# A change to a kernel

A Trainium2 kernel in raw Bass. Each change is traced through the code before it is run; then its result is given, and at the end why.

## The inputs

From the reference program:

~~~python
kernel_name = 'mk_sandwich_d2_jaxref_r4_3179f4'
~~~

The reference program's inputs, by name, type and shape:

~~~text
L0_attn_x: float32 [2, 1024, 1024]
L0_attn_Win: float32 [128, 1024]
L0_attn_bin: float32 [128]
L0_attn_ln1_w: float32 [4, 128]
L0_attn_ln1_b: float32 [4, 128]
L0_attn_phz_re: float32 [4, 128]
L0_attn_phz_im: float32 [4, 128]
L0_attn_lc_re: float32 [4, 128]
L0_attn_lc_im: float32 [4, 128]
L0_attn_sc_lin: float32 [4, 128]
L0_attn_ln2_w: float32 [4, 128]
L0_attn_ln2_b: float32 [4, 128]
L0_attn_W1: float32 [4, 512, 128]
L0_attn_b1: float32 [4, 512]
L0_attn_W2: float32 [4, 128, 512]
L0_attn_b2: float32 [4, 128]
L0_attn_lnl_w: float32 [128]
L0_attn_lnl_b: float32 [128]
L0_attn_Wout: float32 [1024, 128]
L0_attn_bout: float32 [1024]
L0_ffn_w1q: float32 [2752, 256]
L0_ffn_a1: float32 [2, 1024]
L0_ffn_b1: float32 [2752, 2]
L0_ffn_w3q: float32 [2752, 256]
L0_ffn_a3: float32 [2, 1024]
L0_ffn_b3: float32 [2752, 2]
L0_ffn_w2q: float32 [1024, 688]
L0_ffn_a2: float32 [2, 2752]
L0_ffn_b2: float32 [1024, 2]
L1_attn_Wq: float32 [1024, 1024]
L1_attn_Wkv: float32 [1024, 512]
L1_attn_Wo: float32 [1024, 1024]
L1_attn_bo: float32 [1024]
L1_ffn_W_org: float32 [1024, 1024]
L1_ffn_lora_down: float32 [8, 1024, 64]
L1_ffn_lora_up: float32 [8, 64, 1024]
L1_ffn_lora_keys: float32 [8, 128]
L1_ffn_Wq: float32 [128, 1024]
~~~

## The kernel

This version passes the check below. Parts that the changes do not touch are left out, as marked.

~~~python
from contextlib import ExitStack
import numpy as np
import concourse.bass as bass
from concourse import mybir
F32 = mybir.dt.float32
F32R = mybir.dt.float32r
ACT = mybir.ActivationFunctionType
ALU = mybir.AluOpType
AX = mybir.AxisListType.X
MUL, ADD, SUB = ALU.mult, ALU.add, ALU.subtract
NT = 16
D = 1024
# ... lines 13 to 37 left out
    def wait(self, n=None):
        self.e.wait_ge(self.s, self.n if n is None else n)
class K:
    def __init__(self, nc, ctx, io, out):
# ... lines 42 to 46 left out
        self.ones = self.cst[:, 256:384]
# ... lines 48 to 68 left out
    def bank(self, b, n=1):
# ... lines 70 to 168 left out
def load_bias(e, own, bias, ones, buf, loaded, sig):
    own(e.memset(bias[:, :].bitcast(F32), 0.0))
    own(e.memset(ones[:, :].bitcast(F32), 1.0))
# ... lines 172 to 177 left out
class StageA:
    def __init__(self, k, x_src, x_dst, xn_dst):
        self.k, self.x_src = k, x_src
        nc = k.nc
        with ExitStack() as ctx:
# ... lines 183 to 194 left out
            self.hid.append(sb("hid2", [128, 4, 512]))
# ... lines 196 to 203 left out
            self.hid.append(sb("hid3", [128, 4, 512]))
# ... lines 205 to 238 left out
    def plan(self):
# ... lines 240 to 253 left out
        for t in range(NT):
# ... lines 255 to 260 left out
            before = t - (2 if t < 8 else 1)
            add("pe", 1.8, ("tr", t), ("xn", t), ("xl", before) if before >= 0 else None, ("h0", 6) if t == 14 else None)
# ... lines 263 to 274 left out
        before = "phase", 1
        for level in range(7):
            add("dve", (2.1, 2.1, 2.1, 2.1, 2.4, 2.8, 3.5)[level], ("tabs", level), before)
            before = "tabs", level
        for level, l in ((7, 0), (7, 2), (8, 0), (8, 2), (9, 0), (9, 1), (9, 2), (9, 3)):
            add("act", {7: 1.6, 8: 2.0, 9: 1.4}[level], ("tabu", level, l), before)
            before = "tab", level, l
            add("dve", {7: 1.5, 8: 1.9, 9: 1.5}[level] + (.9 if l == 2 and level < 9 else 0), before, ("tabu", level, l))
# ... lines 283 to 303 left out
        for t in range(1, NT):
            for name in ("ld", "stats", "rs", "nm", "xn", "tr", "xh", "xl"):
                steps[name, t][2].append((name, t - 1))
        for g in range(1, 8):
            for name in ("win", "h0"):
                steps[name, g][2].append((name, g - 1))
        for t in range(NT):
            q, before = t // 4, self.out_before(t)
# ... lines 312 to 317 left out
            add("pe", 2.2, ("out", t), ("affine", q, 8), ("bias", 0), ("y", before) if before is not None else None)
# ... lines 319 to 327 left out
            if t:
                for name in ("out", "yst", "yrs", "ynm", "y", "add_", "xst", "xrs", "xnm", "xn_", "stx", "stn"):
                    steps[name, t][2].append((name, t - 1))
        layers = "affine", 3, 8
        for c in range(6):
            over = [("affine", q, 8) for q in OVER[c]]
            add("act", 2.0, ("b_whi", c), ("b_whi", c - 1) if c else None, *over)
            for half in range(2):
                i = 2 * c + half
# ... lines 337 to 374 left out
        for key, (_, _, after) in steps.items():
            for a in after:
                needed[a].append(key)
        left = {key: len(needed[key]) for key in steps}
        ends = [key for key in steps if not left[key]]
        while ends:
            key = ends.pop()
            way[key] = steps[key][1] + .15 + max(map(to_end, needed[key]), default=0) + hurry.get(key, 0)
            for a in steps[key][2]:
                left[a] -= 1
                if not left[a]:
                    ends.append(a)
# ... lines 387 to 391 left out
        while ready:
            first = min(max(at, free.get(steps[key][0], 0.0)) for key, at in ready.items())
            key = max((key for key, at in ready.items() if max(at, free.get(steps[key][0], 0.0)) <= first + .1), key=to_end)
# ... lines 395 to 398 left out
            self.order[engine].append(key)
# ... lines 400 to 495 left out
    def pe_out(self, e, t):
        k, T, q, c, before = self.k, self.tail, t // 4, 128 * (t % 4), self.out_before(t)
# ... lines 498 to 502 left out
        if before is not None:
            e.wait_ge(*k.y_yn(T.T + before + 1))
# ... lines 505 to 845 left out
class StageB:
    def __init__(self, k, first, x_src, xn_src, x_dst, xn_dst):
        self.k, self.first, self.xn_src = k, first, xn_src
        self.then = None
        nc = k.nc
        with ExitStack() as ctx:
# ... lines 852 to 869 left out
            self.prod.append(sb("pr1", [128, 460]))
# ... lines 871 to 918 left out
    def pe_trans(self, e, t, hf):
        k, o = self.k, self.k.bank(5)
        if hf == 0:
# ... lines 922 to 924 left out
            else:
                first = self.first.tail
                e.wait_ge(*k.y_yn(first.T + 13))
# ... lines 928 to 933 left out
    def pe_fold(self, e, t):
# ... lines 935 to 938 left out
        for c in range(8):
            g = c % 4
            m = e.matmul(o[32 * g:32 * g + 32, 0:128], self.a13[:, c, :], self.xT[:, c, :], start=c < 4, stop=c >= 4,
                         skip_group_check=True)
# ... lines 943 to 949 left out
    def pe_up(self, e, t, c):
# ... lines 951 to 953 left out
        if t == 0:
# ... lines 955 to 957 left out
            if c < 2:
                e.wait_ge(*k.y_yn(self.first.tail.T + 14 + c))
# ... lines 960 to 1028 left out
    def act_whi(self, e, c):
        cols = slice(4 * C0[c], 4 * C0[c] + 4 * NS[c])
        e.wait_ge(*self.ldc(6))
        e.wait_ge(*self.first.affine(max(self.first.nth["affine", q, 8] for q in OVER[c])))
        e.copy(self.w13h[:, cols], self.w13[:, cols]).then_inc(self.whi_s.s, 1)
    def act_bhi(self, e, i):
        cols = slice(920 * i, min(920 * i + 920, FH))
        e.wait_ge(*self.ldb(1))
        if i == 0:
            a = self.first
# ... lines 1039 to 1042 left out
    def act_w2hi(self, e, i):
        e.wait_ge(*self.ld2(6))
        T = self.first.tail
# ... lines 1046 to 1106 left out
    def act(self, e):
        T, y = self.tail, self.k.bank(6, 2)
        for t in range(1, NT):
            for c in range(6):
# ... lines 1111 to 1126 left out
                if t == 1 and c == 5:
                    first = self.first.tail
                    for u in (12, 13):
                        e.wait_ge(*self.k.sty[u % first.ny](first.stores(u)))
# ... lines 1131 to 1141 left out
    def wlo(self, e, i):
        c, half = i // 2, i % 2
        a = 4 * C0[c] + 2 * NS[c] * half
# ... lines 1145 to 1274 left out
        e.tensor_tensor(self.gf[:, c, 0:m], self.g2[:, 0:m], self.g2[:, m:2 * m], ADD).then_inc(self.gf_s.s, 1)
    def first_pool(self, e, name, i):
        if name == "b_wlo":
            self.wlo(e, i).then_inc(self.wlop_s.s, 1)
        elif name == "b_xsum":
            self.pool_xsum(e, i)
        else:
            self.pool_gf(e, 0, i)
    def pool(self, e):
        T = self.tail
        for t in range(1, NT):
            for c in range(6):
                if c == 5:
                    T.pool_y(e, t - 1)
                if t + 1 < NT and c == 3:
                    self.pool_xsum(e, t + 1)
                self.pool_gf(e, t, c)
                if t > 1 and c == 3:
                    T.pool_x(e, t - 2)
                if t == 1 and c < 3:
                    self.w2lo(e, 2 * c)
        T.pool_x(e, 14)
        T.pool_y(e, 15)
        T.pool_x(e, 15)
ROUNDS = [(kt, max(128 * kt, 512 * half), 512 * half + 512) for half in range(2) for kt in range(4 * half + 4)]
MAXES = [(t, s, min(128 * t + 128, s + 512)) for t in range(8) for s in range(0, 128 * t + 128, 512)]
SCALE = float(1.0 / 32 ** 0.5)
SLOTS = [(r, g) for r in range(12) for g in range(4)]
HEADS = (0, 2, 4, 6, 1, 3, 5, 7)
LEAD = 12
def q_slots(first, step0, second, step1):
    return [first + step0 * n for n in range(8)] + [second + step1 * n for n in range(8)]
def q_job(o):
    return o, q_slots(48 * o - 112, 2, 48 * o - 94, 2), (48 * o - 95, 48 * o - 73)
JOBS = [("K0", None, None), ("K1", None, None), (0, None, None), (1, None, None), (2, None, None)]
JOBS += [q_job(3), q_job(4), q_job(5), (6, q_slots(172, 2, 188, 2), (194, 204)),
         ("K2", q_slots(208, 1, 218, 1), (217, 227)), (7, q_slots(231, 1, 241, 1), (242, 260)), q_job(8), q_job(9), q_job(10),
         ("K3", q_slots(405, 1, 415, 1), (414, 424)), (11, q_slots(428, 1, 438, 2), (437, 453)), q_job(12), q_job(13),
         q_job(14), q_job(15)]
JOB = {job[0]: n for n, job in enumerate(JOBS)}
RELOAD = [239 + 2 * n for n in range(4)] + [255 + 2 * n for n in range(4)] + [263 + 3 * n for n in range(8)]
WO = [642, 676, 683, 690]
WO_DVE = [728, 730, 732, 734]
# ... lines 1318 to 1323 stand in the diff
        self.k, self.before, self.xn_src = k, before, xn_src
        nc = k.nc
        with ExitStack() as ctx:
            def sb(name, shape, dt=F32):
                return ctx.enter_context(nc.sbuf_tensor("c_" + name, shape, dt))
            self.Q4, self.K4 = sb("Q4", [128, 12, 1024], F32R), sb("K4", [128, 8, 1024], F32R)
            with ExitStack() as early:
                self.x1l = early.enter_context(nc.sbuf_tensor("c_x1l", [128, 4, 1024], F32R))
                xin = [early.enter_context(nc.sbuf_tensor(f"c_xin{i}", [128, 1024], F32)) for i in range(2)]
            self.P = sb("P", [128, 3, 4, 512])
            self.raw = sb("raw", [128, 8, 128])
            self.V = sb("V", [128, 8, 2, 8, 32])
            with ExitStack() as late:
                wo7, _, wo5, wo6 = (late.enter_context(nc.sbuf_tensor(f"c_wo{c}", [128, n], F32))
                                    for c, n in ((7, 1024), (4, 512), (5, 1024), (6, 1024)))
            self.wo_raw = [self.raw[:, :, :].rearrange("p c n -> p (c n)")] * 5 + [wo5[:, :], wo6[:, :], wo7[:, :]]
            self.qh, self.ql = sb("qh", [128, 2, 512], F32R), sb("ql", [128, 512], F32R)
            self.wh, self.wl = sb("wh", [128, 8, 128], F32R), sb("wl", [128, 8, 128], F32R)
            self.mT = [sb(f"mT{i}", [32, 128], F32R) for i in range(2)]
            self.cH, self.cS = sb("cH", [128, 1024]), sb("cS", [128, 1024])
            with ExitStack() as early:
                self.wh2, self.wl2 = (early.enter_context(nc.sbuf_tensor(f"c_w{i}2", [128, 8, 128], F32R)) for i in "hl")
            self.S = sb("S", [128, 4, 512])
            self.xth, self.xtl = sb("xth", [128, 8, 1024], F32R), sb("xtl", [128, 8, 1024], F32R)
        self.then = None
        self.maskw = k.maskw
        self.mc = k.cmat[:, 0:64].rearrange("p (i g t) -> p i g t", i=2, g=4)
        self.rs = k.cmat[:, 64:80]
        self.xin = [xin[0][:, :], xin[1][:, :], self.cH[:, :], self.cS[:, :]]
        self.x1h, self.x1m = self.Q4[:, 0:8, :], self.Q4[:, 8:12, :]
        self.raws = {1: self.V[:, 6:8, :, :, :].rearrange("p a b g d -> p (a b g d)").rearrange("p (c n) -> p c n", c=8)}
        self.wvh = [self.K4[:, 4 * q, :].rearrange("p (c n) -> p c n", c=4) for q in range(2)]
        self.wvl = [self.K4[:, 4 * q + 2, :].rearrange("p (c n) -> p c n", c=4) for q in range(2)]
        self.x1_d = nc.dram_tensor("x1_d", (2, 128, 8, 1024), F32, kind="Internal").ap()
        (self.given_s, self.xtr_s, self.xhi_s, self.xlo_s, self.vmm_s, self.vcp_s, self.qmm_s, self.qhi_s, self.qlo_s,
         self.whi_s, self.wlo_s, self.amax_s, self.mx_s, self.mtr_s, self.mtc_s, self.score_s, self.exp_s, self.diag_s,
         self.pair_s, self.psum_s, self.pv_s, self.sum_s, self.evv_s, self.evs_s, self.rec_s, self.mul_s, self.wo_s) = k.sigs(
            "c_", "given xtr xhi xlo vmm vcp qmm qhi qlo whi wlo amax mx mtr mtc score exp diag pair psum pv sum evv evs rec mul wo")
        self.xld = [Sig(k, "c_x", 16, s, n) for s, n in ((before.ldc, 6), (before.ldb, 1), (before.lda, 1), (before.ld2, 6))]
        self.wld = [Sig(k, f"c_wld{i}", 16) for i in range(2)]
        self.placed, self.k4 = ([Sig(k, f"c_{n}{part}", 16) for part in range(2)] for n in ("placed", "k4"))
        self.mrow = [Sig(k, f"c_mrow{i}", 16) for i in range(2)]
        self.den, self.ctx = [Sig(k, f"c_den{i}", 16) for i in range(2)], [Sig(k, f"c_ctx{i}", 16) for i in range(2)]
        self.x1st, self.x1ld = Sig(k, "c_x1st", 16), [Sig(k, f"c_x1ld{i}", 16) for i in range(2)]
        self.wod = [Sig(k, "c_wod", 16, s, n) for s, n in zip(self.x1ld + self.k4, (8, 8, 48, 48))]
        self.tables()
    def tables(self):
        self.step_at, self.evac_at, self.place_at, self.split_at = {}, {}, {}, {}
        for n, (what, slots, place) in enumerate(JOBS):
            if slots:
                for q, S in enumerate(slots):
                    self.step_at[S] = (n, q)
                self.evac_at[slots[7] + 1], self.evac_at[slots[15] + 1] = (n, 0), (n, 1)
                self.place_at[place[0]], self.place_at[place[1]] = (n, 0), (n, 1)
                soon = n + 1 < len(JOBS) and JOBS[n + 1][1][0] < slots[15] + 8
                for q in range(4):
                    self.split_at.setdefault(slots[15] + 2 + q // (2 if soon else 1), []).append((n + 1, q))
        self.bank_of, self.held_by = {}, {}
        given, keeps = [None] * 3, []
        def turn(o, a):
            b = keeps.pop(0)
            self.bank_of[o, a], self.held_by[o, a] = (3, 4, 6)[b], given[b]
            given[b] = o, a
            return b
        keeps += range(3)
        for o, a in [(0, a) for a in range(48)] + [(0, 48)] + [(1, a) for a in range(LEAD)]:
            keeps.append(turn(o, a))
        for o in range(16):
            for s in range(48):
                A = 48 * o + s + 48 + LEAD
                if A < 768:
# ... lines 1395 to 1402 stand in the diff
                    keeps.append(kept)
                if o not in BY_ROUND and s == 20:
                    keeps.append(turn(o, 49))
        turn(16, 50)
    def turn_bank(self, o, a):
        return self.k.bank(self.bank_of[o, a])
    def weight(self, n):
        io = self.k.io
        if n < 2:
            return io["wv"][:, 128 * n:128 * n + 128]
        what = JOBS[n - 1][0]
        if n == 2 or what in ("K2", "K3"):
            b = 0 if n == 2 else 1
            return io["wk"][:, 128 * b:128 * b + 128]
        j = HEADS[what % 8]
        return io["wq"][:, 128 * j:128 * j + 128]
    @staticmethod
    def piece_of(n):
        return 2 if n < 2 else n + 1
    @staticmethod
    def pieces(n):
        return n + 1 if n < 7 else 4 * n - 17
    @staticmethod
    def job_bank(n, part):
        return 7 if JOBS[n][1] else 5 + 2 * part if n else 6 + part
    def w(self, n):
        return (self.wh2, self.wl2) if n in (3, 5) else (self.wh, self.wl)
    def low(self, n, part):
        return self.cH[:, 512:1024].bitcast(F32R) if 1 <= n < 5 and part else self.ql[:, :]
    def done(self, n, part):
        what = JOBS[n][0]
        if what in ("K0", "K1", "K2", "K3"):
            return self.k4[part](12 * int(what[1]) + 12)
# ... lines 1436 to 1443 stand in the diff
        if E % 2 == 0 and E // 2 in BY_ROUND:
            return self.pv_s(6 * E + 4)
        return self.sum_s(E + 1 - sum(2 * b <= E for b in BY_ROUND))
    def sp_w(self, e, n):
        if n < len(JOBS) + 1:
            if n > 1:
                e.wait_ge(*self.wlo_s(1 if n == 2 else self.pieces(n - 1)))
            e.dma_start(self.raws.get(n, self.raw[:, :, :]), self.weight(n).rearrange("(c p) n -> p c n", p=128)).then_inc(self.wld[n % 2].s, 16)
    def sp_wo(self, e, c):
        n = len(JOBS) + 1 + c
        if c < 5:
            e.wait_ge(*self.wlo_s(self.pieces(n - 1)))
        elif c < 7:
            e.wait_ge(*self.qmm_s(2 * len(JOBS)))
        else:
            for part in range(2):
                e.wait_ge(*self.done(len(JOBS) - 1, part))
        done = self.wld[n % 2] if c < 4 else self.wod[c - 4]
        e.dma_start(self.wo_raw[c], self.k.io["wo"][128 * c:128 * c + 128, :]).then_inc(done.s, 16)
    def sp_x(self, e, u):
        t = (u + 8) % 16
        if u >= 4:
            e.wait_ge(*self.xtr_s(u - 3))
        e.dma_start(self.xin[u % 4], self.xn_src[128 * t:128 * t + 128, :]).then_inc(self.xld[u % 4].s, 16)
    def sp_place(self, e, n, part):
        self.place(e, n, part, range(2) if self.shared(n) else range(4))
    def act_place(self, e, n, part):
        if self.shared(n):
            self.place(e, n, part, range(2, 4))
    @staticmethod
    def shared(n):
        return n < 4
    def place(self, e, n, part, heads):
        what = JOBS[n][0]
        c = slice(512 * part, 512 * part + 512)
        e.wait_ge(*self.qlo_s(2 * n + part + 1))
        if what in ("K0", "K1", "K2", "K3"):
            first = (1, 0, 0, 1)[int(what[1])]
            if what == "K1":
                e.wait_ge(*self.vmm_s(16))
            elif what != "K0":
                e.wait_ge(*self.score_s(192 if what == "K2" else 384))
                e.wait_ge(*self.amax_s(192 if what == "K2" else 384))
            for g in heads:
                j, s = 2 * g + first, slice(32 * g, 32 * g + 32)
# ... lines 1489 to 1532 left out
    FINISH = (8, 12, 20, 24, 42), (8, 12, 13, 16, 36)
    def finish_at(self, S, step):
        first, second = ((S - f[step]) // 48 if (S - f[step]) % 48 == at else -1 for f, at in zip(self.FINISH, (16, 0)))
        return 2 * first if first >= 0 else 2 * second - 1 if second > 0 else None
    def sp_first(self, e, i):
        B = self.before
# ... lines 1539 to 1555 left out
    def sp(self, e):
# ... lines 1557 to 1572 left out
        for o in range(16):
            for s in range(48):
                S = 48 * o + s
# ... lines 1576 to 1584 left out
                if S in WO_IN:
                    self.sp_wo(e, WO_IN.index(S))
# ... lines 1587 to 1596 left out
    def pe_x(self, e, u):
        k, bk = self.k, 2 * (u % 2)
        e.wait_ge(*self.xld[u % 4](u // 4 + 1))
        if u == 0:
            e.wait_ge(*self.before.gate_s(96))
# ... lines 1602 to 1626 left out
    def pe_job(self, e, n, q):
        what, slots, _ = JOBS[n]
        part, c = q // 8, q % 8
        if c == 0:
# ... lines 1631 to 1638 left out
            if n == 0:
                e.wait_ge(*self.k.y_yn(self.before.tail.T + 16))
# ... lines 1641 to 1651 left out
    def pe_turn(self, e, o, a):
        if self.held_by[o, a]:
            o2, a2 = self.held_by[o, a]
            if a2 >= 49:
                e.wait_ge(*self.evs_s(2 * o2 + (1 if a2 == 49 else 0)))
            else:
                e.wait_ge(*(self.mtc_s(o2 + 1) if a2 == 48 else self.mx_s(48 * o2 + a2 + 1)))
        return self.turn_bank(o, a)
    def pe_amax(self, e, o, a):
        g, (t, lo, hi) = a // 12, MAXES[a % 12]
        for part in range(2):
            if a == 0:
                e.wait_ge(*self.placed[part](12 * o + 12))
            if a == 0 and o in (0, 8, 12):
                e.wait_ge(*self.k4[part]({0: 24, 8: 36, 12: 48}[o]))
        bank = self.pe_turn(e, o, a)
        e.matmul(bank[:, 0:hi - lo], self.Q4[0:96, 4 * (o % 3) + g, 128 * t:128 * t + 128],
                 self.K4[0:96, HEADS[o % 8], lo:hi], start=True, stop=True).then_inc(self.amax_s.s, 1)
    def pe_mrow(self, e, o):
        e.wait_ge(*self.mx_s(48 * o + 48))
        bank = self.pe_turn(e, o, 48)
        e.transpose(bank[0:32, 0:128], self.mc[:, o % 2, :, :].rearrange("p g t -> p (g t)"), self.k.ident
                    ).then_inc(self.mtr_s.s, 1)
    def pe_score(self, e, o, r, g):
        kt, lo, hi = ROUNDS[r]
        i = 48 * o + 4 * r + g
        if r == 0 and g == 0:
            e.wait_ge(*self.mrow[o % 2](o // 2 + 1))
        if i == 0:
            e.wait_ge(*self.given_s(2))
        if i >= 3:
            e.wait_ge(*self.exp_s(i - 2))
        e.matmul(self.k.bank(i % 3)[:, 0:hi - lo], self.K4[0:97, HEADS[o % 8], 128 * kt:128 * kt + 128],
                 self.Q4[0:97, 4 * (o % 3) + g, lo:hi], start=True, stop=True).then_inc(self.score_s.s, 1)
    def pe_pv(self, e, o, r):
        k, (kt, lo, hi) = self.k, ROUNDS[r]
        half = lo // 512
        E = 2 * o + half
        e.wait_ge(*self.exp_s(48 * o + 4 * r + 4))
        if lo == 128 * kt:
            e.wait_ge(*self.diag_s(8 * o + kt + 1))
        if kt == 0 and E > 0:
            e.wait_ge(*self.evv_s(E))
        P = self.P[:, (12 * o + r) % 3, :, :]
        for g in range(4):
            m = e.matmul(k.bank(5)[32 * g:32 * g + 32, lo - 512 * half:512], self.V[:, kt, o // 8, HEADS[o % 8], :],
# ... lines 1698 to 1721 stand in the diff
        for u in range(18):
            if u < 16:
                self.pe_x(e, u)
            if u > 1:
                self.pe_v(e, u - 2)
            if u in (10, 11):
                for q in range(8):
                    self.pe_job(e, 0, 8 * (u - 10) + q)
        for n in (1, 2):
            for q in range(16):
                self.pe_job(e, n, q)
        ahead = [(0, a) for a in range(48)] + [(1, a) for a in range(LEAD)]
        for q in range(32):
            self.pe_job(e, 3 + q // 16, q % 16)
            for o, a in ahead[max(0, 60 * (q - 10) // 22):max(0, 60 * (q - 9) // 22)]:
                self.pe_amax(e, o, a)
                if a == 47:
                    self.pe_mrow(e, 0)
        for o in range(16):
            for s, (r, g) in enumerate(SLOTS):
                S = 48 * o + s
                self.pe_score(e, o, r, g)
                A = S + 48 + LEAD
                if A < 768:
                    self.pe_amax(e, A // 48, A % 48)
                if s == 38 and o < 15:
                    self.pe_mrow(e, o + 1)
                if S in self.step_at:
                    self.pe_job(e, *self.step_at[S])
                if g == 1 and S > 8:
                    self.pe_pv(e, *divmod(S // 4 - 2, 12))
                if s == 5 and o > 0:
                    self.pe_sum(e, 2 * o - 1)
                if s == 20 and o not in BY_ROUND:
                    self.pe_sum(e, 2 * o)
        self.pe_pv(e, 15, 10)
        self.pe_pv(e, 15, 11)
    def act_w(self, e, n):
        if n < len(JOBS) + 1:
            e.wait_ge(*self.wld[n % 2](n // 2 + 1))
            if n < 2:
                raw = self.raws.get(n, self.raw[:, :, :])
                for q in range(2):
# ... lines 1765 to 1781 left out
        cols = slice(128 * (u % 8), 128 * (u % 8) + 128)
        e.wait_ge(*self.xtr_s(u + 1))
        e.copy((self.x1h if u < 8 else self.xth)[:, :, cols], self.k.bank(2 * (u % 2), 2).rearrange("p (c n) -> p c n", c=8)
               ).then_inc(self.xhi_s.s, 1)
    def act_v(self, e, u):
        e.wait_ge(*self.vmm_s(u + 1))
        src = self.k.bank(4 + u % 2)[:, 0:256]
        e.copy(self.V[:, u % 8, :, (u // 8 + 1) % 2:8:2, :], src.rearrange("p (b g d) -> p b g d", b=2, g=4)
               ).then_inc(self.vcp_s.s, 1)
    def act_job(self, e, n, part):
        e.wait_ge(*self.qmm_s(2 * n + part + 1))
        if n > 0:
            e.wait_ge(*self.done(n - 1, part))
        e.copy(self.qh[:, part, :], self.k.bank(self.job_bank(n, part))).then_inc(self.qhi_s.s, 1)
    def act_mrow(self, e, o):
        e.wait_ge(*self.mtr_s(o + 1))
        if o >= 2:
            e.wait_ge(*self.mrow[o % 2](o // 2))
        e.copy(self.mT[o % 2][:, :], self.turn_bank(o, 48)[0:32, 0:128]).then_inc(self.mtc_s.s, 1)
    def act_x1(self, e, n):
        part, q, low = n // 8, n // 2 % 4, n % 2
        c = slice(512 * part, 512 * part + 512)
        e.wait_ge(*self.xlo_s(4 * part + 4))
        x = (self.x1m if q < 2 else self.x1l)[:, 2 * q % 4:2 * q % 4 + 2, c] if low else self.x1h[:, 2 * q:2 * q + 2, c]
        e.dma_start(self.x1_d[low, :, 2 * q:2 * q + 2, c], x.bitcast(F32)).then_inc(self.x1st.s, 16)
    def act_reload(self, e, n):
        part, q, low = n // 8, n // 2 % 4, n % 2
        c = slice(512 * part, 512 * part + 512)
        e.wait_ge(*self.qmm_s(2 * JOB[7] + part + 1))
        e.dma_start((self.xtl if low else self.xth)[:, 2 * q:2 * q + 2, c].bitcast(F32), self.x1_d[low, :, 2 * q:2 * q + 2, c]
                    ).then_inc(self.x1ld[part].s, 16)
    def act_exp(self, e, o, r, g):
        kt, lo, hi = ROUNDS[r]
        i, R = 48 * o + 4 * r + g, 12 * o + r
        e.wait_ge(*self.score_s(i + 1))
        if g == 0 and R >= 3:
            e.wait_ge(*self.pv_s(R - 2))
        if R >= 3:
            o3, r3 = divmod(R - 3, 12)
            if r3 == 0 and g % 2 == 0 and o3 not in BY_ROUND:
                e.wait_ge(*self.psum_s(self.adds(o3, 1, g // 2)))
            elif r3 in (2, 3) and g == 0 and o3 not in BY_ROUND:
                e.wait_ge(*self.psum_s(self.adds(o3, r3)))
            elif r3 in (4, 5):
# ... lines 1826 to 1832 stand in the diff
        c = slice(512 * (E % 2), 512 * (E % 2) + 512)
        if sums:
            e.wait_ge(*self.summed(E))
            if E >= 2:
                e.wait_ge(*self.mul_s(E - 1))
            e.copy(self.cS[:, c], self.turn_bank(*self.sum_turn(E))).then_inc(self.evs_s.s, 1)
            return
        e.wait_ge(*self.pv_s(12 * (E // 2) + (4, 12)[E % 2]))
        if E >= 2:
            e.wait_ge(*self.ctx[E % 2](E // 2))
        e.copy(self.cH[:, c], self.k.bank(5)).then_inc(self.evv_s.s, 1)
    def act(self, e):
        for u in range(19):
            if 1 < u < 16:
                self.act_x(e, u)
            if u in (6, 12):
                self.act_w(e, 2 if u == 6 else 3)
            if u >= 3:
                self.act_v(e, u - 3)
            if u in (12, 13):
                self.act_job(e, 0, u - 12)
            if u in (14, 15):
                self.act_place(e, 0, u - 14)
            if 6 <= u < 14:
                self.act_x1(e, 2 * u - 12)
                self.act_x1(e, 2 * u - 11)
        for n in range(1, 5):
            for part in range(2):
                self.act_job(e, n, part)
                self.act_place(e, n, part)
                if n == 4 and part == 0:
                    self.act_mrow(e, 0)
            if n < 4:
                self.act_w(e, n + 3)
        for o in range(16):
            for s, (r, g) in enumerate(SLOTS):
                S = 48 * o + s
                if s == 6 and o > 0:
                    self.act_evac(e, 2 * o - 1, 1)
                if s == 22:
                    self.act_evac(e, 2 * o, 1)
                self.act_exp(e, o, r, g)
                if s == 6 and o > 0:
# ... lines 1876 to 1882 left out
                for q in range(4):
                    if S - q in WO:
                        self.act_wo(e, WO.index(S - q), q)
                if S in RELOAD:
                    self.act_reload(e, RELOAD.index(S))
# ... lines 1888 to 1914 left out
    def dve_pair(self, e, o, g):
        e.wait_ge(*self.exp_s(48 * o + 21 + g))
        e.wait_ge(*self.summed(2 * o - (o in BY_ROUND)))
        a, b = (self.P[:, (12 * o + r) % 3, g, :] for r in (4, 5))
        e.tensor_tensor(self.S[:, g, :], a, b, ADD).then_inc(self.pair_s.s, 1)
    def dve_last(self, e, n, g):
        o, r = LAST[n]
        kt, lo, hi = ROUNDS[r]
        cols = slice(512 - hi + lo, 512)
        e.wait_ge(*self.exp_s(48 * o + 4 * r + g + 1))
        if lo == 128 * kt:
            e.wait_ge(*self.diag_s(8 * o + kt + 1))
        if (o, r) == (14, 7):
            e.wait_ge(*self.psum_s(self.adds(14, 6)))
        else:
            e.wait_ge(*(self.pair_s(60 + g + 1) if (o, r) == (15, 6) else self.dsum_s(n - 1, g)))
        e.tensor_tensor(self.S[:, g, cols], self.S[:, g, cols], self.P[:, (12 * o + r) % 3, g, 0:hi - lo], ADD
                        ).then_inc(self.psum_s.s, 1)
# ... lines 1933 to 1948 left out
    def dve_job(self, e, n, part):
        e.wait_ge(*self.qhi_s(2 * n + part + 1))
        before = [(0, 0)] if (n, part) == (0, 1) else [(0, 1)] if (n, part) == (1, 0) else \
            [(n - 1, part)] if 2 <= n < 5 or (n, part) == (5, 0) else [(n - 1 + part, 1 - part)] if n >= 5 else []
        for m in before:
# ... lines 1954 to 1956 left out
    def dve_amax(self, e, o, a):
        g, (t, lo, hi) = a // 12, MAXES[a % 12]
        n = hi - lo
        m, r = self.mc[:, o % 2, g, t:t + 1], self.turn_bank(o, a)[:, 0:n]
# ... lines 1961 to 1963 left out
        if hi < 128 * t + 128:
            e.tensor_reduce(m, r, AX, ALU.max).then_inc(self.mx_s.s, 1)
            return
        if lo > 0:
            e.wait_ge(*self.mx_s(48 * o + a))
        e.tensor_tensor_reduce(out=r, in0=r, in1=self.maskw[:, 512 - n:512], scale=1.0, scalar=m if lo > 0 else -3.0e38,
# ... lines 1970 to 1973 left out
    def dve(self, e):
        k = self.k
        for u in range(16):
            if u > 1:
                self.dve_x(e, u)
            if u == 4:
                e.wait_ge(*k.x_xn(self.before.tail.xn(15)))
# ... lines 1981 to 1997 left out
        for o in range(16):
            for s in range(48):
                S = 48 * o + s
# ... lines 2001 to 2008 left out
                    if n + 1 not in POOL_W.values():
                        self.low_w4(e, n + 1, q)
                for q in range(4):
                    if S - q in WO:
                        self.dve_wo(e, WO.index(S - q), q)
                E = self.finish_at(S, 2)
                if E is not None:
                    self.dve_rec(e, E)
                for n in {708: [0], 712: [1], 716: [2], 720: [3], 724: [4], 747: [5], 751: [6], 757: [7], 761: [8]}.get(S, ()):
                    for g in range(4):
                        self.dve_last(e, n, g)
                if S in WO_DVE:
                    self.dve_wo8(e, 4 + WO_DVE.index(S))
                if S == 738:
                    self.then.first_dve(e)
        for n in (9, 10):
            for g in range(4):
                self.dve_last(e, n, g)
    def pool_mul(self, e, E):
        c = slice(512 * (E % 2), 512 * (E % 2) + 512)
        e.wait_ge(*self.den[E % 2](7 * (E // 2) + 7))
        e.tensor_tensor(self.cH[:, c], self.cH[:, c], self.cS[:, c], MUL).then_inc(self.mul_s.s, 1)
    def pool(self, e):
        S = self.S
        e.wait_ge(*self.k.x_rs(self.before.tail.xn(15)))
        e.memset(self.K4[96:97, 1:8:2, :].bitcast(F32), -1.0).then_inc(self.given_s.s, 1)
        e.wait_ge(*self.vmm_s(16))
        e.memset(self.K4[96:97, 0:8:2, :].bitcast(F32), -1.0).then_inc(self.given_s.s, 1)
        for o in range(16):
            for r, (kt, lo, hi) in enumerate(ROUNDS):
                P, n = self.P[:, (12 * o + r) % 3, :, :], hi - lo
                if r == 6 and (o, r) not in LAST:
                    e.wait_ge(*self.pair_s(4 * o + 4))
                    e.wait_ge(*self.exp_s(48 * o + 4 * r + 2))
                    e.tensor_tensor(S[:, 0:2, :], S[:, 0:2, :], P[:, 0:2, :], ADD)
                    e.wait_ge(*self.exp_s(48 * o + 4 * r + 4))
                    e.tensor_tensor(S[:, 2:4, :], S[:, 2:4, :], P[:, 2:4, :], ADD).then_inc(self.psum_s.s, 1)
                    continue
                e.wait_ge(*self.exp_s(48 * o + 4 * r + 4))
                if lo == 128 * kt:
                    e.affine_select(out=P[:, :, 0:128], in_=P[:, :, 0:128], compare_op=ALU.is_ge, fill=0.0, base=0,
                                    pattern=[[0, 4], [1, 128]], channel_multiplier=-1).then_inc(self.diag_s.s, 1)
                if (o, r) in POOL_W:
                    for q in range(4):
# ... lines 2053 to 2059 stand in the diff
                if r == 1:
                    if o > 0:
                        e.wait_ge(*self.summed(2 * o - 1))
                    for gs in (slice(0, 2), slice(2, 4)):
                        P0 = self.P[:, 12 * o % 3, gs, :]
# ... lines 2065 to 2071 stand in the diff
CHUNKS = CHUNKS + [(u + 8, end) for u, end in CHUNKS]
COEFS = [(9, 0), (9, 1), (10, 0), (10, 1), (17, 0), (17, 1), (18, 0), (18, 1)]
class StageD:
    def __init__(self, k, first, before, x_src, x_mid, xn_mid, x_dst):
        self.k, self.before, self.xn_mid, self.x_mid = k, before, xn_mid, x_mid
        nc = k.nc
        with ExitStack() as ctx:
            def sb(name, shape, dt=F32):
                return ctx.enter_context(nc.sbuf_tensor("d_" + name, shape, dt))
            self.acc, self.wqT = sb("acc", [128, 1024]), sb("wqT", [128, 8, 128])
            x1, x2 = sb("x1", [128, 1024]), sb("x2", [128, 1024])
            self.inr = [sb(f"in{i}", [128, 1024]) for i in range(2)]
            self.xh, self.xl = sb("xh", [128, 8, 128], F32R), sb("xl", [128, 8, 128], F32R)
            self.bo, self.one = sb("bo", [128, 1024], F32R), sb("one", [128, 128], F32R)
            self.org = sb("org", [128, 1024])
            self.xr = [sb("x0", [128, 1024]), x1, x2]
            self.keyT, self.sm = sb("keyT", [128, 8]), sb("sm", [128, 2, 64])
            y0 = sb("y0", [128, 1024])
            w0 = sb("wh0", [128, 8, 1024], F32R), sb("wl0", [128, 8, 1024], F32R)
            self.dn, self.up = sb("dn", [128, 4, 1024]), sb("up", [128, 4, 1024])
            self.yr = [y0] + [sb(f"y{i}", [128, 1024]) for i in (1, 2)]
            sb("pad", [128, 504])
            sb("wh1", [128, 8, 1024], F32R), sb("wl1", [128, 8, 1024], F32R)
            self.wo = before.xth, before.xtl
            self.W = [w0, self.wo]
        self.ldi = [Sig(k, f"d_ldi{i}", 16) for i in range(2)]
        self.ldb, self.ldd, self.ldo, self.ldu = (Sig(k, "d_ld" + n, 16) for n in "bdou")
        self.bias, self.whi, self.wlo, self.xhi, self.xlo, self.out, self.sums, self.acc_s = k.sigs(
            "d_", "bias whi wlo xhi xlo out sums acc")
        self.cd, self.cp, self.ca, self.ups, self.eff, self.sum, self.tr = (
            Sig(k, "d", 1, s, NT) for s in (first.var, first.rs, first.nm, first.xn, first.tr, first.xh, first.xl))
        xs, ys = [x[:, :] for x in self.xr], [y[:, :] for y in self.yr]
        self.T = Tail(k, xs, ys, x_src, x_mid, xn_mid), Tail(k, xs, ys, x_mid, x_dst, None)
    def tail(self, u):
        return self.T[u // NT], u % NT
    def sp_in(self, e, u):
        k, src = self.k, u % NT * 128
        if u >= NT + 2:
            e.wait_ge(*self.tr(u - NT - 1))
        elif u >= 2:
            e.wait_ge(*self.xlo(2 * u - 2))
        if u < NT:
            e.dma_start(self.inr[u % 2][:, :].rearrange("p (c n) -> p c n", c=8),
                        k.ctxT.rearrange("(c p) n -> p c n", p=128)[:, :, src:src + 128]).then_inc(self.ldi[u % 2].s, 16)
# ... lines 2116 to 2119 left out
    def sp_x(self, e, u):
        k, (T, t) = self.k, self.tail(u)
        if NT <= u < NT + 3:
            first, last = self.T[0], NT - 3 + (t - 1) % 3
            e.wait_ge(*k.stx[t](first.places(last)))
            e.wait_ge(*k.x_xn(first.xn(last)))
        if u >= NT:
            first = self.T[0]
            e.wait_ge(*k.stx[t % 3](first.places(t)))
# ... lines 2129 to 2133 left out
    def sp_first(self, e):
        C = self.before
# ... lines 2136 to 2143 left out
    def sp_second(self, e):
        C = self.before
# ... lines 2146 to 2150 left out
    def sp(self, e):
        k, io = self.k, self.k.io
        for u in range(2 * NT + 1):
# ... lines 2154 to 2162 left out
            if (u, 0) in CHUNKS:
                self.sp_org(e, CHUNKS.index((u, 0)))
# ... lines 2165 to 2167 left out
            if (u, 1) in CHUNKS[1:]:
                self.sp_org(e, CHUNKS.index((u, 1)))
# ... lines 2170 to 2187 left out
    def pe_out(self, e, u, half):
        k, (T, t) = self.k, self.tail(u)
        wh, wl = self.wo if u < NT else self.W[t // 8]
        e.wait_ge(*self.xlo(2 * u + half + 1))
        if half == 0 and u in (NT, NT + 8):
            e.wait_ge(*self.wlo(u - 8))
        if half == 0 and u >= 2:
            T2, t2 = self.tail(u - 2)
            e.wait_ge(*k.y_yn(T2.T + t2 + 1))
        if half == 1 and u == 0:
            e.wait_ge(*self.bias(1))
        if half == 0 and u == 0:
            e.wait_ge(*self.before.wlo_s(self.before.pieces(len(JOBS) + 4)))
            e.wait_ge(*self.before.wo_s(8))
        if half == 0 and u == 1:
            e.wait_ge(*self.before.evs_s(32))
            e.wait_ge(*self.before.evv_s(32))
        for c in range(4 * half, 4 * half + 4):
# ... lines 2206 to 2213 left out
        if half == 1 and u < NT:
# ... lines 2215 to 2217 left out
    def pe_coef(self, e, n):
        k, b, step = self.k, n // 4, n % 4
        s = self.sm[:, b, :]
        if step == 0:
            e.wait_ge(*self.acc_s(8 * b + 8))
            if b == 1:
                e.wait_ge(*self.sum(8))
            for c in range(8):
                m = e.matmul(k.bank(6)[:, c:c + 1], self.acc[:, 128 * c:128 * c + 128], k.ones[:, 0:1], start=True, stop=True)
# ... lines 2227 to 2236 left out
        else:
            e.wait_ge(*self.cd(5 * b + 4))
            e.matmul(k.bank(7)[:, 8:16], k.ones[0:1, :], s[0:1, 40:48], start=True, stop=True).then_inc(self.cp.s, 1)
    def pe_chunk(self, e, c):
# ... lines 2241 to 2244 left out
        else:
            e.wait_ge(*self.sum(c))
# ... lines 2247 to 2251 left out
    def pe(self, e):
        for u in range(2 * NT):
            for half in range(2):
                self.pe_out(e, u, half)
                if u == 0 and half == 0:
                    self.before.pe_sum(e, 31)
                if half == 0 and NT <= u + 1 < 2 * NT:
                    self.pe_tr(e, u + 1)
                if (u, half) in COEFS:
                    self.pe_coef(e, COEFS.index((u, half)))
                if (u, half) in CHUNKS:
                    self.pe_chunk(e, CHUNKS.index((u, half)))
    def tile_in(self, u, half):
        if u < NT:
            return self.inr[u % 2][:, 512 * half:512 * half + 512].rearrange("p (c n) -> p c n", c=4)
        return self.k.bank(4 + half).rearrange("p (c n) -> p c n", c=4)
    def act_hi(self, e, u, half):
# ... lines 2269 to 2272 left out
        if u > 0:
            e.wait_ge(*self.out(2 * u - 1 + half))
        e.copy(self.xh[:, 4 * half:4 * half + 4, :], self.tile_in(u, half)).then_inc(self.xhi.s, 1)
    def act_y(self, e, u):
        k, (T, t) = self.k, self.tail(u)
        if NT <= u < NT + 3:
            first, last = self.T[0], NT - 3 + (t - 1) % 3
            e.wait_ge(*k.sty[t](first.stores(last)))
# ... lines 2281 to 2287 left out
    def act_chunk(self, e, c):
        e.wait_ge(*self.sum(c + 1))
        e.copy(self.W[c // 8][0][:, c % 8, :], self.org[:, :]).then_inc(self.whi.s, 1)
    def act(self, e):
        for u in range(2 * NT + 1):
# ... lines 2293 to 2296 left out
            if (u - 1, 1) in CHUNKS:
                self.act_chunk(e, CHUNKS.index((u - 1, 1)))
            if u + 1 < 2 * NT:
                self.act_hi(e, u + 1, 0)
            if u == 0:
                self.before.act_evac(e, 31, 1)
            if u in (10, 18):
                self.act_exp(e, u // 18)
            if (u, 0) in CHUNKS:
                self.act_chunk(e, CHUNKS.index((u, 0)))
            if 0 < u <= NT:
                self.T[0].act_x(e, u - 1)
    def dve_lo(self, e, u, half):
        e.wait_ge(*self.xhi(2 * u + half + 1))
        cs = slice(4 * half, 4 * half + 4)
        e.tensor_tensor(self.xl[:, cs, :], self.tile_in(u, half), self.xh[:, cs, :].bitcast(F32), SUB).then_inc(self.xlo.s, 1)
# ... lines 2313 to 2346 left out
    def dve_chunk(self, e, c):
# ... lines 2348 to 2350 left out
        e.tensor_tensor(self.org[:, :], self.org[:, :], self.k.bank(6, 2), ADD).then_inc(self.sum.s, 1)
        e.wait_ge(*self.whi(c + 1))
        e.tensor_tensor(l[:, c % 8, :], self.org[:, :], h[:, c % 8, :].bitcast(F32), SUB).then_inc(self.wlo.s, 1)
    def first_dve(self, e):
        C = self.before
# ... lines 2356 to 2358 left out
        for half in range(2):
            self.dve_lo(e, 0, half)
    def dve(self, e):
        k = self.k
        own = k.mine["dve"].on(e)
        for u in range(2 * NT + 1):
            if 0 < u < 2 * NT:
                self.dve_lo(e, u, 1)
            if u == 1:
                self.before.dve_rec(e, 31)
# ... lines 2369 to 2373 left out
            if (u - 1, 1) in COEFS:
                self.dve_coef(e, own, COEFS.index((u - 1, 1)))
            if (u - 1, 1) in CHUNKS:
                self.dve_chunk(e, CHUNKS.index((u - 1, 1)))
# ... lines 2378 to 2381 left out
            if (u, 0) in COEFS:
                self.dve_coef(e, own, COEFS.index((u, 0)))
            if (u, 0) in CHUNKS:
                self.dve_chunk(e, CHUNKS.index((u, 0)))
# ... lines 2386 to 2388 left out
    def pool(self, e):
        k = self.k
        for u in range(2 * NT):
            T, t = self.tail(u)
            T.pool_y(e, t)
            if u == 0:
                self.before.pool_mul(e, 31)
# ... lines 2396 to 2408 left out
def program(nc, io, out):
    with ExitStack() as ctx:
# ... lines 2411 to 2413 left out
        stages.append(StageB(k, stages[0], s[0], s[1], s[2], s[3]))
        stages[0].then = stages[1]
        stages.append(StageC(k, stages[1], s[3]))
        stages[1].then = stages[2]
        stages.append(StageD(k, stages[0], stages[2], s[2], s[4], s[5], out))
# ... lines 2419 to 2510 left out
~~~

## The check

Each version is built for the chip and then run in the instruction-level simulator with its race detector on. The run must end, and the outputs must be finite and agree with the reference within bounds. A version can fail by a data race, a semaphore race, a deadlock, NaN or inf, wrong values, a read of memory that it has not written, or a refusal by the build. The simulator fills memory that was never written with NaN and refuses most reads of bytes that still belong to an earlier tile.

## Change 1, to the kernel above

~~~diff
--- before.py
+++ after.py
@@ -1318,6 +1318,10 @@
 WO_IN = [S - 4 for S in WO] + [697, 698, 699, 700]
 LAST = [(14, r) for r in range(7, 12)] + [(15, r) for r in range(6, 12)]
 BY_ROUND = (4, 5, 14, 15)
+ON_PE = (8,)
+def pool_rounds(o):
+    first = [] if o in BY_ROUND else [1, 1, 2, 3]
+    return first + [r for r in range(6, 12) if (o, r) not in LAST and r not in ON_PE]
 POOL_W = {(4, 8): JOB[7] + 1, (8, 9): JOB[11] + 1}
 class StageC:
     def __init__(self, k, before, xn_src):
@@ -1395,8 +1399,10 @@
                     keeps.append(turn(A // 48, A % 48))
                 if s == 38 and o < 15:
                     keeps.append(turn(o + 1, 48))
+                if s == 4 * ON_PE[0] + 9 and o < 14:
+                    held = turn(o + 1, 50)
                 if s == 5 and o > 0:
-                    keeps.append(turn(o, 50))
+                    keeps.append(held if o < 15 else turn(o, 50))
                 if o in BY_ROUND and s == 9:
                     kept = turn(o, 49)
                 if o in BY_ROUND and s == 21:
@@ -1436,8 +1442,8 @@
         return self.placed[part](12 * what + 12)
     @staticmethod
     def adds(o, r, piece=1):
-        first = 10 * o - 4 * sum(b < o for b in BY_ROUND)
-        return first + (r + piece if r == 1 else r + 1 if r < 6 else r - (5 if o in BY_ROUND else 1))
+        before = sum(len(pool_rounds(b)) for b in range(o))
+        return before + 1 + pool_rounds(o).index(r) + (piece if r == 1 else 0)
     def dsum_s(self, n, g):
         return self.psum_s(self.adds(14, 6) + 4 * n + g + 1)
     def summed(self, E):
@@ -1698,24 +1704,29 @@
                          P[:, g, 0:hi - lo], start=kt == 0, stop=kt == 4 * half + 3, skip_group_check=True)
         if half == 0 and o in BY_ROUND:
             m = self.pe_sums(e, o, r)
+        if r in ON_PE and o < 14:
+            m = self.pe_sums(e, o, r)
         m.then_inc(self.pv_s.s, 1)
     @staticmethod
     def sum_turn(E):
         return (E // 2, 49) if E % 2 == 0 else (E // 2 + 1, 50)
     def pe_sums(self, e, o, r):
         kt, lo, hi = ROUNDS[r]
-        turn = self.sum_turn(2 * o)
-        bank = self.pe_turn(e, *turn) if kt == 0 else self.turn_bank(*turn)
+        half = hi > 512
+        turn = self.sum_turn(2 * o + half)
+        first, last = (ON_PE[0], None) if half else (0, 3)
+        bank = self.pe_turn(e, *turn) if r == first else self.turn_bank(*turn)
         for g in range(4):
-            m = e.matmul(bank[32 * g:32 * g + 32, lo:512], self.k.ones[:, 0:32], self.P[:, (12 * o + r) % 3, g, 0:hi - lo],
-                         start=kt == 0, stop=kt == 3, skip_group_check=True)
+            m = e.matmul(bank[32 * g:32 * g + 32, lo - 512 * half:512], self.k.ones[:, 0:32],
+                         self.P[:, (12 * o + r) % 3, g, 0:hi - lo], start=r == first, stop=r == last, skip_group_check=True)
         return m
     def pe_sum(self, e, E):
         o = E // 2
-        e.wait_ge(*(self.dsum_s(4 if o == 14 else 10, 3) if E in (29, 31) else self.psum_s(self.adds(o, 11 if E % 2 else 3))))
-        bank = self.pe_turn(e, *self.sum_turn(E))
+        e.wait_ge(*(self.dsum_s(4 if o == 14 else 10, 3) if E in (29, 31) else self.psum_s(self.adds(o, pool_rounds(o)[-1] if E % 2 else 3))))
+        begun = E % 2 and o < 14
+        bank = self.turn_bank(*self.sum_turn(E)) if begun else self.pe_turn(e, *self.sum_turn(E))
         for g in range(4):
-            m = e.matmul(bank[32 * g:32 * g + 32, :], self.k.ones[:, 0:32], self.S[:, g, :], start=True, stop=True,
+            m = e.matmul(bank[32 * g:32 * g + 32, :], self.k.ones[:, 0:32], self.S[:, g, :], start=not begun, stop=True,
                          skip_group_check=True)
         m.then_inc(self.sum_s.s, 1)
     def pe(self, e):
@@ -1826,7 +1837,7 @@
                 e.wait_ge(*self.pair_s(4 * o3 + g + 1))
             elif (o3, r3) in LAST:
                 e.wait_ge(*self.dsum_s(LAST.index((o3, r3)), g))
-            elif r3 > 5 and o3 < 15 and g == 0:
+            elif r3 > 5 and r3 not in ON_PE and o3 < 15 and g == 0:
                 e.wait_ge(*self.psum_s(self.adds(o3, r3)))
         e.activation(self.P[:, R % 3, g, 0:hi - lo], self.k.bank(i % 3)[:, 0:hi - lo], ACT.Exp, scale=SCALE).then_inc(self.exp_s.s, 1)
     def act_evac(self, e, E, sums):
@@ -2053,7 +2064,7 @@
                         self.low_w4(e, POOL_W[o, r], q)
                 if o > 0 and r in (0, 4):
                     self.pool_mul(e, 2 * o - (2 if r == 0 else 1))
-                if r in (0, 4, 5) or (o, r) in LAST or r < 4 and o in BY_ROUND:
+                if r not in pool_rounds(o):
                     continue
                 if lo == 128 * kt:
                     e.wait_ge(*self.diag_s(8 * o + kt + 1))
@@ -2065,7 +2076,7 @@
                         e.tensor_copy(S[:, gs, 0:128], P0[:, :, 0:128])
                         e.tensor_tensor(S[:, gs, 128:512], P0[:, :, 128:512], P[:, gs, 0:384], ADD).then_inc(self.psum_s.s, 1)
                     continue
-                e.wait_ge(*self.psum_s(self.adds(o, r - 1)))
+                e.wait_ge(*self.psum_s(self.adds(o, pool_rounds(o)[pool_rounds(o).index(r) - 1])))
                 e.tensor_tensor(S[:, :, 512 - n:512], S[:, :, 512 - n:512], P[:, :, 0:n], ADD).then_inc(self.psum_s.s, 1)
         self.pool_mul(e, 30)
 CHUNKS = [(11, 1)] + [(12 + n // 2, n % 2) for n in range(7)]
~~~

### Trace

1. Hunks in order.
 - Constants: adds `ON_PE = (8,)` and `pool_rounds(o)`, the list of Pool adds for each o.
 - `tables`: a PSUM turn `(o+1, 50)` is popped at s == 41 for o < 14, and its bank goes back to `keeps` at s == 5 of the next o.
 - `adds`: `psum_s` counts are recomputed from `pool_rounds`.
 - `pe_pv`: round 8 for o < 14 also calls `pe_sums`, before the `pv_s` increment.
 - `pe_sums`: handles half 1, bank `(o+1, 50)`, start at r == 8, no stop.
 - `pe_sum`: odd E with o < 14 continues that bank with `start=False`.
 - `act_exp`: round 8 no longer waits on `psum_s`.
 - `pool`: skips rounds not in the list; the chain wait uses the previous list entry.

2. Geometry of round 8. `ROUNDS` gives r 0..3 with lo 0,128,256,384 and hi 512, then r 4..11 with kt 0..7, lo 512,512,512,512,512,640,768,896 and hi 1024. Round 8 is kt=4, lo=512, n=512, a diagonal round of full width. Does its start matmul cover every column that later accumulates? The output is `bank[32g:32g+32, 0:512]`, 512 fp32 = 2 KiB, one bank. Each g lies in its own 32-partition quadrant. The Trainium skill's PSUM page states that a start clears bits per bank and quadrant, so four starts in four quadrants do not clear one another. The columns are all covered.

3. Counts of `adds`. For o in 0..3 and 6..13 the list is [1,1,2,3,6,7,9,10,11], 9 adds; for o=4,5 it is [6,7,9,10,11], 5; for o=14 [6], 1; for o=15 empty. With `before` = 0: piece 0 gives 1, piece 1 gives 2, r=2 gives 3, r=3 gives 4, r=6 gives 5, 7 gives 6, 9 gives 7, 11 gives 9. Pool's increments at o=0 are two at r=1, then one each at 2,3,6,7,9,10,11: 9 in all. For o=4, `before` is 36, r=6 gives 37 and r=11 gives 41. o=5 ends at 46, o=13 at 46+72=118, and `adds(14, 6)` is 119. The counts agree.

4. Can `index(r)` be asked for a missing round? `act_exp` calls `adds(o3, r3)` for r3 in 6,7,9,10,11 after the `LAST` branch, so o3=14 reaches it only with 6. `pe_sum` uses `pool_rounds(o)[-1]` only for o < 14 when E is odd, since 29 and 31 take `dsum_s`; even E uses 3 only where o is not in `BY_ROUND`. `dsum_s` and `dve_last` use (14, 6), present. Pool reaches its chain wait only after `if r not in pool_rounds(o): continue`. No lookup fails.

5. Pool's chain. r=2 looks at the entry before index 2, which is 1, and `adds(o,1)` with piece 1 is 2: both pieces done. r=9 waits for round 7, count 6. r=6 takes its own branch first. For r=8 Pool still waits `exp_s`, does `affine_select` with `diag_s`, and runs the `POOL_W` work for (4,8) before the `continue`. No chain wait is lost.

6. Who protects P of round 8 now? The sum must see the masked block: `pe_pv` waits `exp_s(48*o+36)` and `diag_s(8*o+5)` before any matmul, so both writers are done. For reuse, exp of round 11 runs `e.wait_ge(*self.pv_s(R - 2))` at g == 0; with R = 12o+11 that is 12o+9, the increment of round 8. It now hangs on the last matmul of `pe_sums`; the TensorE page states that matmuls complete in program order, so the `pv` matmuls are done too. Pool's mask write precedes through `diag_s`. The dropped `psum_s` wait guarded a Pool read that no longer exists.

7. Turn order against issue order. `pe_pv(o, 8)` falls where S//4-2 = 12o+8 and g == 1: s = 41, after that slot's `pe_score` and `pe_amax`. The table pops `held` at 4*8+9 = 41, after the A turn. `pe_sum(2o+1)` comes at s == 5 of o+1, after `pe_pv(o, 11)` in the same slot, and there the bank is appended. The table matches PE's order.

8. Does another user enter the held bank between? Walk one o with banks b0,b1,b2: s38 amax b0, mrow b1; s39 b2; s40 b0; s41 amax b1, held b2; s42 b0, s43 b1, and so on through s=5 of the next o. Held b2 waits `mx_s` of the s39 amax through `held_by`. `kept` for `BY_ROUND` lasts s 9 to 21, so two holds never overlap. After s=5, b2 is last in `keeps`, taken about s=8, with a wait `evs_s(2*o2)`, o2 = o+1. That is evacuation E=2o+1, the (2o+2)th increment. The bank stays private until ACT has read it.

9. Accumulation. `pe_sum` uses `begun` for odd E and o < 14, so it adds S on bits set at round 8; no other matmul starts in that bank. S holds rounds 4,5,6,7,9,10,11 and the bank holds 8: each once. E=29 and 31 keep a fresh start, with round 8 of o=14,15 added by `dve_last`; `pe_sums` is skipped there for r=8. For o=4,5 half 0, first=0 and last=3 as before. Operand forms are those of `pe_sum`: ones, fp32 P, quadrant outputs.

10. Ends. `held` is set for o 0..13 as (1..14, 50) and returned at o 1..14; o=15 takes `turn(15, 50)`, used by `pe_sum(29)`. `turn(16, 50)` remains after the loop. The amax stream ends at S=707, o=14 s=35, beyond the last hold.

11. Deadlock with two banks for s 41..5? PE at s=42 waits `mx_s` of s40's amax, one earlier than before. DVE's place for `dve_amax` in its slot loop is left out. Of the printed DVE calls near there, `dve_rec` at s=36 and 13 and the late `dve_last` depend on earlier slots or at most on the exp of their own slot; the `kept` window already runs two banks. The held wait at s=41 needs only s39's maximum. ACT's exp of round 11 waits for `pv` at s=41, while PE's score at s=47 needs exp of slot 44, later than s=41 in issue. ACT's evacuation at s=6 needs the PE sum of s=5, which needs Pool round 11, which needs exp of o's last round, already issued. No cycle shows.

12. S reuse: Pool r=1 waits `summed(2*o-1)` and `dve_pair` waits `summed`, both counting `pe_sum` increments, whose number is unchanged. This stays ordered.

13. No fault was found. The riskiest new access is the PSUM bank held from s=41 to s=5 and reopened with `start=False`; it is closed by the single `turn` popped at 41 and appended at 5, and by `held_by` waits on both sides. The forecast is a pass, with a small residue for the unprinted DVE order under two banks.

Verdict before the run: it passes the check (chance of passing: 88 in 100).

### Result

The version passed the check. It also gave the right result on a Trainium2 chip.

## Why change 1 passed

A near version failed with a data race:

~~~text
RaceCondition: Single-core race (core 0)
WRITE(c_P) without proper synchronization with prior op READ(c_P) which is Pool instruction #424, but this WRITE is only synchronized with Pool instructions through #422.
Prior Instruction I-24995 :  PL TensorCopy wait:S[s_c_diag]>=2 out=[dt.float32@c_S_set:[[2048, 128], [512, 2], [1, 128]]] in=[dt.float32@c_P_set:[[6144, 128], [512, 2], [1, 128]]] 
Current Instruction I-15390 : ACT Activation wait:S[s_c_psum]>=0 out=[dt.float32@c_P_set:[[6144, 128], [1, 128]]] in=[dt.float32@PS_set:[[4096, 128], [1, 128]], 0, 0.17677669529663687, 0] func=ActivationFunctionType.Exp  update:S[s_c_exp]++1
~~~

From that version to this one:

~~~diff
--- before.py
+++ after.py
@@ -1444,5 +1444,5 @@
     def adds(o, r, piece=1):
         before = sum(len(pool_rounds(b)) for b in range(o))
-        return before + (piece if r == 1 else 1) + pool_rounds(o).index(r)
+        return before + 1 + pool_rounds(o).index(r) + (piece if r == 1 else 0)
     def dsum_s(self, n, g):
         return self.psum_s(self.adds(14, 6) + 4 * n + g + 1)
~~~

The easiest place to break is `adds`, whose result every printed `psum_s` wait uses. For o=0 Pool's two additions of round 1 raise `psum_s` to 1 and 2. The passing line, `before + 1 + pool_rounds(o).index(r) + (piece if r == 1 else 0)`, returns 1 and 2, and 3 for round 2.

The near version's `(piece if r == 1 else 1)` drops one for round 1 only: it returns 0 and 1. `act_exp` with r3 == 0 and g = 0 waits on `self.psum_s(self.adds(o3, 1, g // 2))`, hence `wait:S[s_c_psum]>=0` in the message, which is met at once. The Exp of round 3 (128 columns) then overwrites P slot 0, while Pool's TensorCopy of `P0[:, :, 0:128]`, instruction I-24995, still reads it. The message names that pair and says that the write is ordered only through Pool #422, against a read at #424. Round 2's Pool wait would also be one short there; the message does not show its effect.

The rule, from the code and the message, is that a wait that is to free bytes of a buffer must count far enough to cover their last reader. The new accumulation holds too: the bank is popped at s == 41, returned at s == 5, and its next taker waits for `evs_s` 2o+2.

The trace in hindsight. The forecast was right. Step 3 decided it: it recounted both pieces as 1 and 2 against Pool's increments. It did not name the r3 == 0 wait of `act_exp` that uses them; step 4 lists only later rounds there.

Step 11 is false in "one earlier than before": with three banks, s=42 would reuse the bank of s=39, so waiting for s=40's maximum is one amax later. Its conclusion of no cycle stands. Step 1 is loose in "round 8 no longer waits on `psum_s`": the Exp that lost this wait is that of round 11, which reuses the P slot of round 8, as step 6 says.

Step 11 also rested on DVE's left-out slot order. The pass settles that doubt for the simulated run, and the separate chip run gave the right result.

To carry over. When a function that turns a round into a semaphore count is rewritten, compute it for every piece of a split round, first trip included, and compare each value with the increment of the reader that the wait must cover. A result of 0 protects nothing.
